# A change to a kernel

A Trainium2 kernel in raw Bass. Each change is traced through the code before it is run; then its result is given, and at the end why.

## The inputs

From the reference program:

~~~python
kernel_name = 'mk_gnn_preln_d2_gnn_r8_c0dd5c'
~~~

The reference program's inputs, by name, type and shape:

~~~text
x: float32 [12500, 96]
src: int32 [400000]
dst: int32 [400000]
edge_attr_32: float32 [400000, 32]
L0_gnn_W0: float32 [2, 96, 96]
L0_gnn_b0: float32 [2, 96]
L0_gnn_W1: float32 [2, 96, 96]
L0_gnn_b1: float32 [2, 96]
L0_gnn_W2: float32 [2, 192, 96]
L0_gnn_b2: float32 [2, 96]
L1_gnn_mW1: float32 [128, 96]
L1_gnn_mb1: float32 [96]
L1_gnn_mW2: float32 [96, 96]
L1_gnn_mb2: float32 [96]
L1_gnn_gW1: float32 [128, 96]
L1_gnn_gb1: float32 [96]
L1_gnn_gW2: float32 [96, 1]
L1_gnn_gb2: float32 [1]
L1_gnn_uW1: float32 [192, 96]
L1_gnn_ub1: float32 [96]
L1_gnn_uW2: float32 [96, 96]
L1_gnn_ub2: float32 [96]
L1_gnn_ln_g: float32 [96]
L1_gnn_ln_b: float32 [96]
~~~

## The kernel

This version passes the check below. Parts that the changes do not touch are left out, as marked.

~~~python
import concourse.bass as bass
from concourse import mybir
from contextlib import ExitStack
F32 = mybir.dt.float32
BF16 = mybir.dt.bfloat16
F16 = mybir.dt.float16
I32 = mybir.dt.int32
ALU = mybir.AluOpType
ACT = mybir.ActivationFunctionType
AX = mybir.AxisListType
N, E, D, ED = 12500, 400000, 96, 32
D1 = D + 1
P = 128
EPS = 1e-5
UNROLL = 5
TPC = 5
CE = TPC * P
NCHUNK = E // CE
NT = E // P
CHUNKS, TILES = NT, 1
BODIES = NCHUNK // UNROLL
WIN_BITS = 5
WIN = 1 << WIN_BITS
ROUNDS_MAX = (N - 1) // WIN + 1
SCRATCH = N + WIN
SB = (N - 1) // P + 1
LAST = N - (SB - 1) * P
DB = P
NBLK = SB
WD = 2
WPB = DB // WD
NPAIR = NBLK // 2
NZ = 24
ND = NBLK - NZ
ZT = 34
ZP = ZT // 2
ZE = ZT * P
ZRUN, ZRUN2 = (8, 8, 1), (9, 8, 0)
NBODY = NZ // 2
G0 = NZ // 2
NG = ND // 2
GR = NG + 1
HR = ND + 1
# ... lines 44 to 49 stand in the diff
TB = 2 * QUAD
HOTS = 2
SIDE = 2
BPB = WPB // TB
PARTS = BPB
PW = TB * WD
WC = WD * SB
EW = P
JC = 50
JB = 10
CB_ROWS = 2 * E + 4 * P
NO_CODE = 4.0e6
ROUND_MAX = (E - 1) // EW + 1
PC = 256
Q3 = 3 * D
HALF = 49
PAD = 1043
NB = 100
BL = 5
GN = NB * BL
GROUPS = N // GN
GBODIES = GROUPS // UNROLL
assert BODIES * NB == N
assert NCHUNK * CE == E and BODIES * UNROLL == NCHUNK and GBODIES * UNROLL * GN == N
RING5, BACK5 = [0, 1, 2, 3, 4], [5, 5, 5, 5, 5]
RING2, BACK2 = [0, 1, 0, 1, 0], [1, 3, 2, 2, 2]
RING3, BACK3 = [0, 1, 2, 0, 1], [2, 2, 5, 3, 3]
CREDIT = 5
def free_at(count, back):
    return count + (CREDIT + 1 - back)
def done_at(count):
    return count + (CREDIT + 1)
def skewed(eng, bodies, before, stages, blocks=(), blocks_before=None):
    most = max(skew for _, skew in [*stages, *blocks])
    peeled = max(1, -(-most // UNROLL))
    def place(first, k, skew):
        back = -(-max(skew - k, 0) // UNROLL)
        return (first - back if back else first), k - skew + UNROLL * back
    def emit(first, k, wanted):
        for stage, skew in blocks:
            j, kk = place(first, k, skew)
            if wanted(skew) and kk == 0 and not (isinstance(j, int) and j == bodies - 1):
                stage(j, j + blocks_before)
        for stage, skew in stages:
            if wanted(skew):
                body, kk = place(first, k, skew)
                total = body + before if before is not None else body
                stage(body * UNROLL + kk, kk, total * UNROLL + kk, total)
    for item in range(peeled * UNROLL):
        emit(item // UNROLL, item % UNROLL, lambda skew: item >= skew)
    with eng.Fori(peeled, bodies) as b:
        for k in range(UNROLL):
            emit(b, k, lambda skew: True)
    for item in range(most):
        emit(bodies + item // UNROLL, item % UNROLL, lambda skew: item < skew)
def gnn(nc, x, src, dst_tiles, dst_rows, edge_t, W0T, b0, W1T, b1, W2, b2, mW1, mb1, mW2T, mb2,
        gW1, gb1, gW2, gb2, uW1, ub1, uW2, ub2, ln_g, ln_b, out,
        rows_h, rows_x1, rows_p, x_mid, extents):
    ctx = ExitStack()
    with ctx:
        def sb(name, shape, dt=F32):
            return ctx.enter_context(nc.sbuf_tensor(name, shape, dt))
        feat = sb("feat", [D1, SCRATCH + NB])
        dense_rounds = sb("dense_rounds", [P, 1], I32)
        rebuilt = sb("rebuilt", [1, 2], I32)
        dst_rel = sb("dst_rel", [P, NCHUNK * TPC])
        start_f = sb("start_f", [1, NCHUNK])
        start_i = sb("start_i", [1, NCHUNK], I32)
        rounds_i = sb("rounds_i", [P, 1], I32)
        rounds_w = sb("rounds_w", [P, 1])
        block_at = sb("block_at", [1, BODIES], I32)
        first_left = sb("first_left", [P, 1], I32)
# ... lines 122 to 129 stand in the diff
        wu_sum = sb("wu_sum", [D1, D])
        uw2 = sb("uw2", [D, D])
        ident_b = sb("ident_b", [D1, D])
        gw2_row = sb("gw2_row", [P, D])
        gb2_half = sb("gb2_half", [P, 1])
        lng_row = sb("lng_row", [NB, D])
        lnb_row = sb("lnb_row", [NB, D])
        eps_wide = sb("eps_wide", [P, 1])
        eps_col = eps_wide[0:NB, :]
        codes_of = sb("codes_of", [P, WC, SIDE], BF16)
        ident_low = sb("ident_low", [P, P], BF16)
        first_edge = sb("first_edge", [P, GR], I32)
        neg_window = sb("neg_window", [P, GR])
        neg_block = sb("neg_block", [P, NZ])
        z_first = sb("z_first", [P, NZ])
        z_now = sb("z_now", [P, NZ])
        z_idx = sb("z_idx", [P, NZ], I32)
        cb = nc.dram_tensor("cb", (CB_ROWS, 2), F32, kind="Internal").ap()
        e0_dram = nc.dram_tensor("e0_dram", (P, JC), I32, kind="Internal").ap()
        e0_flat = e0_dram.rearrange("p c -> (p c)").rearrange("(o e) -> o e", o=1)
        e0f_dram = nc.dram_tensor("e0f_dram", (P, JC), F32, kind="Internal").ap()
        e0f_flat = e0f_dram.rearrange("p c -> (p c)")
        neg_dram = nc.dram_tensor("neg_dram", (P, JC), F32, kind="Internal").ap()
        neg_flat = neg_dram.rearrange("p c -> (p c)").rearrange("(o e) -> o e", o=1)
        idx_dram = nc.dram_tensor("idx_dram", (P, NT), I32, kind="Internal").ap()
        y_rows = nc.dram_tensor("y_rows", (N, D), F32, kind="Internal").ap()
        src_pad = nc.dram_tensor("src_pad", (E + PADS, 1), I32, kind="Internal").ap()
        dst_pad = nc.dram_tensor("dst_pad", (E + PADS, 1), I32, kind="Internal").ap()
        g_rows = nc.dram_tensor("g_rows", (N, Q3), BF16, kind="Internal").ap()
        halves = [(0, HALF), (HALF, SB)]
        blocks_a = [nc.dram_tensor(f"blocks_a{h}", (ND, P, b - a, DB), BF16, kind="Internal").ap()
                    for h, (a, b) in enumerate(halves)]
        def semaphores(own):
            used = []
            def name(n):
                used.append(nc.alloc_semaphore(name=n))
                return used[-1]
            def clear():
                nc.clear_and_free_semaphores(used)
                nc.all_engine_barrier()
            own.callback(clear)
            return (lambda *list_: [name(n) for n in list_]), (lambda n: [name(f"{n}{k}") for k in range(5)])
        passed = ctx.enter_context(nc.semaphore("passed"))
        def hold(eng):
            eng.sem_inc(passed, 1)
        def node_rows(table, g):
            return table[bass.ds(g * GN, GN), :].rearrange("(b p) f -> p b f", p=NB)
        def columns(t, rows, g):
            return t[0:rows, bass.ds(g * GN, GN)]
        def node_norm_first():
            with ExitStack() as own:
                names, slots = semaphores(own)
                def ps(name, shape):
                    return own.enter_context(nc.psum_tensor(name, shape, F32))
                def tmp(name, shape, dt=F32):
                    return own.enter_context(nc.sbuf_tensor(name, shape, dt))
                w0t = tmp("w0t", [D, 2, D1])
                w1t = tmp("w1t", [D, 2, D1])
                mw2t = tmp("mw2t", [D, D1])
# ... lines 189 to 192 left out
                last_row = tmp("last_row", [1, D1])
# ... lines 194 to 212 left out
                p_w = ps("p_w", [D1, 5, 512])
                p_t = ps("n0_pt", [D, 2, 512])
# ... lines 215 to 224 left out
                loads = [(w_pre[0:D, 0:D], mW1[0:D, :]), (w_pre[0:D, D:2 * D], gW1[0:D, :]),
                         (w_pre[D:D1, 0:D], mb1), (w_pre[D:D1, D:2 * D], gb1),
                         (w_edge[:, 0:D], mW1[D:D + ED, :]), (w_edge[:, D:2 * D], gW1[D:D + ED, :]),
                         (wu_self[0:D, :], uW1[0:D, :]), (wu_self[D:D1, :], ub1),
                         (uw1b[:, :], uW1[D:2 * D, :]), (uw2[:, :], uW2), (ident_b[D:D1, :], ub2),
# ... lines 230 to 233 left out
                         (mw2t[:, 0:D], mW2T), (mw2t[:, D:D1], mb2)]
                for i in range(2):
                    loads += [(w0t[:, i, 0:D], W0T[i]), (w0t[:, i, D:D1], b0[i]),
                              (w1t[:, i, 0:D], W1T[i]), (w1t[:, i, D:D1], b1[i]),
                              (w2a[:, i, :], W2[i, 0:D, :]), (w2b[:, i, :], W2[i, D:2 * D, :]),
                              (b2r[:, i, :], b2[i])]
                block = own.enter_context(nc.Block())
# ... lines 241 to 247 left out
                def _(pool):
# ... lines 249 to 261 left out
                    pool.memset(feat[D:D1, :], 1.0).then_inc(ones_done, 1)
# ... lines 263 to 272 left out
                def _(dve):
# ... lines 274 to 276 left out
                    dve.memset(last_row[:, D:D1], 1.0).then_inc(consts, 1)
# ... lines 278 to 284 left out
                    dve.memset(feat[0:D, SCRATCH:SCRATCH + NB], 1.0).then_inc(iota_done, 1)
# ... lines 286 to 311 left out
                    def keep(g, k, count, body):
                        dve.wait_ge(turned, done_at(count))
                        dve.tensor_copy(columns(feat, D, g), p_t[:, RING2[k], 0:GN])\
# ... lines 315 to 340 left out
                    dve.wait_ge(wide, 12)
                    dve.tensor_scalar(widest[:, 3:4], widest[:, 2:3], float(-NB), None, ALU.is_ge)\
                        .then_inc(wide, 1)
                    dve.tensor_scalar(widest[:, 4:5], widest[:, 1:2], 1.0, None, ALU.is_le).then_inc(wide, 1)
                    dve.wait_ge(wide, 14)
                    dve.tensor_tensor(widest[:, 5:6], widest[:, 3:4], widest[:, 4:5], ALU.mult)\
                        .then_inc(wide, 1)
                    dve.wait_ge(wide, 15)
                    dve.tensor_scalar(widest[:, 7:8], widest[:, 5:6], float(BODIES - 1), None, ALU.mult)\
                        .then_inc(wide, 1)
                    dve.tensor_scalar(widest[:, 8:9], widest[:, 1:2], float(BODIES - 1), None, ALU.mult)\
                        .then_inc(wide, 1)
                    dve.tensor_scalar(widest[:, 6:7], widest[:, 5:6], float(-SCRATCH), float(SCRATCH),
                                      ALU.mult, ALU.add).then_inc(wide, 1)
                    dve.wait_ge(wide, 18)
                    dve.tensor_tensor(widest[:, 9:10], widest[:, 8:9], widest[:, 7:8], ALU.subtract)\
                        .then_inc(wide, 1)
                    dve.tensor_copy(first_left[:, :], widest[:, 7:8]).then_inc(wide, 1)
                    dve.tensor_scalar(nodes_f[:, :], nodes_f[:, :], widest[:, 6:7], None, ALU.max)\
                        .then_inc(wide, 1)
                    dve.wait_ge(wide, 21)
                    dve.tensor_copy(left_base[:, :], widest[:, 9:10]).then_inc(wide, 1)
                    dve.tensor_copy(block_at[:, :], nodes_f[0:1, :]).then_inc(wide, 1)
                    dve.wait_ge(wide, 23)
                    dve.wait_ge(tiles_in, 16)
                    dve.tensor_tensor(dst_rel[:, :].rearrange("p (c t) -> p c t", t=TPC),
                                      dst_i.rearrange("p (c t) -> p c t", t=TPC),
                                      starts[:, :].unsqueeze(2).broadcast_to([P, NCHUNK, TPC]),
                                      ALU.subtract).then_inc(rel_done, 1)
                    dve.wait_ge(rel_done, 1)
                @block.scalar
                def _(act):
                    for to, of in loads:
                        act.dma_start(to, of).then_inc(w_in, 16)
                    act.sem_inc(std_done, CREDIT)
                    act.sem_inc(row_done, CREDIT)
                    act.wait_ge(consts, 3)
                    def root(g, k, count, body):
                        act.wait_ge(var_done, count + 1)
                        act.wait_ge(norm_done, free_at(count, BACK5[k]))
                        act.activation(std[:, k, :], mean_var[:, k, :, 1], ACT.Sqrt,
                                       bias=eps_col[:, :]).then_inc(std_done, 1)
                    def relu(g, k, count, body):
                        act.wait_ge(norm_done, done_at(count))
                        act.wait_ge(turned, free_at(count, BACK5[k]))
                        for b in range(BL):
                            i = act.activation(row[:, k, b, :], xin[:, k, b, :], ACT.Relu,
                                               scale=std[:, k, b:b + 1], bias=shift[:, k, b:b + 1])
                        i.then_inc(row_done, 1)
                    skewed(act, GBODIES, None, [(root, 0), (relu, 1)])
# ... lines 391 to 397 stand in the diff
                @block.tensor
                def _(pe):
                    pe.wait_ge(sel_set, 2)
                    pe.sem_inc(turned, CREDIT)
                    def turn(g, k, count, body):
                        pe.wait_ge(row_done, done_at(count))
                        pe.wait_ge(feat_done, free_at(count, BACK2[k]))
                        for b in range(BL):
                            i = pe.transpose(p_t[:, RING2[k], b * NB:(b + 1) * NB], row[:, k, b, :],
                                             ident[0:NB, 0:NB])
                        i.then_inc(turned, 1)
                    skewed(pe, GBODIES, None, [(turn, 0)])
                    pe.wait_ge(w_in, 16 * len(loads))
                    pe.wait_ge(consts, 3)
                    for i in range(2):
                        pe.matmul(p_w[:, i, 0:D], w1t[:, i, :], w2a[:, i, :], start=True, stop=False)
                        pe.matmul(p_w[:, i, 0:D], last_row[:, :], b2r[:, i, :], start=False, stop=True)
                        pe.matmul(p_w[:, 2 + i, 0:D], w0t[:, i, :], w2b[:, i, :], start=True, stop=True)
                    pe.matmul(p_w[:, 4, 0:D], mw2t[:, :], uw1b[:, :], start=True, stop=True).then_inc(w_mul, 1)
        def block_rows(table, j):
            return table[bass.ds(j * NB, NB), :]
        def rounds_of(eng):
            return eng.value_load(rounds_i[0:1, 0:1], min_val=1, max_val=ROUNDS_MAX)
        def left_blocks(eng, stages):
            left = eng.value_load(first_left[0:1, 0:1], min_val=0, max_val=BODIES - 1)
            base = eng.value_load(left_base[0:1, 0:1], min_val=0, max_val=ROUNDS_MAX * (BODIES - 1))
            with eng.Fori(left, BODIES) as j:
                for stage in stages:
                    stage(j, base + j)
        def in_place(stage):
            return lambda j, done: stage(j, done, j * NB)
        def columns_at(eng, reg, j):
            eng.reg_load(reg, block_at[0:1, bass.ds(j, 1)])
            return eng.snap(reg, min_val=0, max_val=SCRATCH)
        def gathered_at(body):
            return body * (16 * TPC) + 16 * TPC
        def edge_tables():
            with ExitStack() as own:
                names, slots = semaphores(own)
                def tmp(name, shape, dt=F32):
                    return own.enter_context(nc.sbuf_tensor(name, shape, dt))
                src_e, dst_e = tmp("src_e", [P, NT], I32), tmp("dst_e", [P, NT + 2], I32)
                pairs = tmp("pairs", [P, NT, 2])
                big = tmp("big", [P, JB * CE])
                his = tmp("his_e", [P, NCHUNK])
                src_r = tmp("src_r", [P - 3, TPC * 5, P], I32)
                idx_t = tmp("idx_t", [P, NT], I32)
                pad = tmp("pad", [P, PAD])
                j_i, j_f, neg = tmp("j_i", [P, JC], I32), tmp("j_f", [P, JC]), tmp("neg", [P, JC])
                chunk_f, chunk_i = tmp("chunk_f", [P, JC]), tmp("chunk_i", [P, JC], I32)
# ... lines 448 to 459 left out
                p_turn = own.enter_context(nc.psum_tensor("e_turn", [P, 2, 512], F32))
                p_first = own.enter_context(nc.psum_tensor("e_first", [P, 2, 512], F32))
                p_sum = own.enter_context(nc.psum_tensor("e_sum", [P, 512], F32))
# ... lines 463 to 477 left out
                block = own.enter_context(nc.Block())
# ... lines 479 to 545 left out
                def _(dve):
# ... lines 547 to 593 left out
                    for h in range(JC // JB):
                        cols = slice(h * JB, (h + 1) * JB)
                        targets = j_f[:, cols].unsqueeze(2)
# ... lines 597 to 601 left out
                        dve.tensor_reduce(below[:, cols], tall[:, :, 0:NCHUNK], AX.X, ALU.add)\
                            .then_inc(e0_step, 1)
                        dve.wait_ge(e0_step, step + 2)
                        dve.tensor_scalar(chunk_f[:, cols], below[:, cols], float(NCHUNK - 1), None,
                                          ALU.min).then_inc(e0_step, 1)
                        dve.wait_ge(e0_step, step + 3)
                        dve.tensor_copy(chunk_i[:, cols], chunk_f[:, cols]).then_inc(chunk_done, 1)
# ... lines 609 to 613 left out
                        dve.tensor_reduce(below[:, cols], tall, AX.X, ALU.add).then_inc(e0_step, 1)
# ... lines 615 to 662 left out
                        .then_inc(most_step, 1)
                    dve.wait_ge(most_step, 7)
                    dve.tensor_scalar(most[:, 3:4], most[:, 2:3], float(ROUND_MAX), None, ALU.add)\
                        .then_inc(most_step, 1)
                    dve.wait_ge(most_step, 8)
                    dve.tensor_copy(dense_rounds[0:1, :], most[:, 3:4]).then_inc(most_step, 1)
                    dve.tensor_scalar(most[:, 4:5], most[:, 3:4], 1.0, None, ALU.is_le).then_inc(most_step, 1)
                    dve.wait_ge(most_step, 10)
                    dve.tensor_scalar(rebuilt[:, 0:1], most[:, 4:5], float(1 - ND), float(ND), ALU.mult,
                                      ALU.add).then_inc(most_step, 1)
                    dve.tensor_scalar(rebuilt[:, 1:2], most[:, 4:5], float(1 - PARTS), float(PARTS), ALU.mult,
                                      ALU.add).then_inc(most_step, 1)
                    dve.wait_ge(most_step, 12)
                    dve.wait_ge(tables_done, 6)
                @block.scalar
                def _(act):
                    act.wait_ge(rows_in, 16)
                    src_f = src_r[:, :, :].bitcast(F32)
                    act.activation(src_f, src_r[:, :, :], ACT.Copy).then_inc(cast_done, 1)
                    for b in range(7):
                        act.wait_ge(turned, b + 1)
                        n = min(4, 25 - 4 * b) * (P - 3)
                        act.activation(idx_t[:, b * 500:b * 500 + n], p_turn[:, b % 2, 0:n], ACT.Copy)\
                            .then_inc(kept, 1)
                @block.tensor
                def _(pe):
                    src_f = src_r[:, :, :].bitcast(F32)
                    pe.wait_ge(cast_done, 1)
                    for b in range(7):
                        if b >= 2:
                            pe.wait_ge(kept, b - 1)
                        for g in range(4 * b, min(4 * b + 4, 25)):
                            col = (g - 4 * b) * (P - 3)
                            i = pe.transpose(p_turn[:, b % 2, col:col + P - 3], src_f[:, g, :],
                                             ident[0:P - 3, 0:P - 3])
                        i.then_inc(turned, 1)
                    pe.wait_ge(viol_done, 1)
                    pe.wait_ge(ones_set, 2)
                    hold(pe)
                    pe.matmul(p_sum[:, 0:1], ones[:, :], viol[:, :], start=True, stop=True)\
                        .then_inc(summed, 1)
                    pe.wait_ge(e0_back, 64)
                    pe.transpose(p_first[:, 0, 0:GR], e0_g[:, :], ident[0:GR, 0:GR])\
                        .then_inc(firsts_turned, 1)
                    pe.wait_ge(most_step, 2)
                    pe.transpose(p_first[0:1, 1, 0:NPAIR], most_g[:, :], ident[0:NPAIR, 0:NPAIR])\
                        .then_inc(most_turned, 1)
        def node_terms(layer, g3):
            with ExitStack() as own:
                names, slots = semaphores(own)
# ... lines 713 to 755 stand in the diff
                    hold(act)
                    for b in range(batches + 1):
                        if b < batches:
# ... lines 759 to 780 stand in the diff
                    dve.memset(g3[:, SB - 1, :], 0.0).then_inc(cleared, 1)
                    for b in range(batches + 1):
                        if b < batches:
                            dve.wait_ge(high_done, b + 1)
# ... lines 785 to 799 stand in the diff
                def _(sp):
                    stored, sent = [0, 0], 0
# ... lines 802 to 818 stand in the diff
                            stored[b % 2] += 16
                    sent += terms_out(batches - 1)
                    sp.wait_ge(rows_out, sent)
                    for k in range(2):
                        sp.wait_ge(own_out[k], stored[k])
        def rounds_dense(eng):
            return eng.value_load(dense_rounds[0:1, 0:1], min_val=1, max_val=ROUND_MAX)
        def hots_of(dve, to_m, to_b, of_codes):
            last = None
            for part, to, width in ((0, to_m, WC), (1, to_b, P)):
                shape = [P, TB // SIDE, width, SIDE]
                last = dve.tensor_tensor(
                    to, codes_of[:, 0:width, :].unsqueeze(1).broadcast_to(shape),
                    of_codes[:, part, :].rearrange("p (g s) -> p g s", s=SIDE).unsqueeze(2).broadcast_to(shape),
                    ALU.is_equal)
            return last
        def quad_counts(pe, p_to, m_of, b_of, half):
            for w in range(QUAD):
                g, s = (half * QUAD + w) // SIDE, w % SIDE
                last = pe.matmul(p_to[:, w, 0:WC], b_of[:, g, :, s], m_of[:, g, :, s], start=True, stop=True)
            return last
        def quad_copied(act, to, p_of):
            return act.activation(to.rearrange("p a (w c) -> p a w c", c=WD),
                                  p_of[:, :, 0:WC].rearrange("p w (a c) -> p a w c", c=WD), ACT.Copy)
        def rows_in(d):
            return LAST if isinstance(d, int) and d == ND - 1 else DB
        def block_half(d, h):
            return blocks_a[h][bass.ds(d, 1), :, :, :].rearrange("o p a c -> p (o a c)")
        def block_of(table, d):
            return table[bass.ds((d + NZ) * DB, rows_in(d)), :]
        def gathered_block(table, z):
            return table[bass.ds(z * DB, DB), :]
        def three_parts(p_z):
            return p_z[:, 0:Q3].rearrange("p (t f) -> p f t", f=D)
        def pair_hots(dve, to, of_rel):
            shape = [P, P, SIDE]
            return dve.tensor_tensor(to, codes_of[:, 0:P, :], of_rel.unsqueeze(1).broadcast_to(shape), ALU.is_equal)
        def pair_sums(pe, p_z, hot, got, j):
            for k in range(SIDE):
                t = SIDE * j + k
                last = pe.matmul(p_z[:, 0:Q3], hot[:, :, k], got[:, t % ZP, :], start=t == 0, stop=t == ZT - 1)
            return last
        def edge_runs(pool, to_src, to_dst, z, rec_in):
            at = bass.IndirectOffsetOnAxis(z_idx[:, z:z + 1], axis=0)
            pool.indirect_dma_start(to_src, None, src_pad, at).then_inc(rec_in, 16)
            pool.indirect_dma_start(to_dst, None, dst_pad, at).then_inc(rec_in, 16)
        def edge_rows(pool, to, of_src, t, sem):
            return pool.indirect_dma_start(to, None, g_rows, bass.IndirectOffsetOnAxis(of_src[:, t:t + 1], axis=0))\
                .then_inc(sem, 16)
        def parts_of(p_y, rows, u):
            return p_y[0:rows, u, 0:Q3].rearrange("p (t f) -> p f t", f=D)
        def first_layer(g3, blk):
            with ExitStack() as own:
                names, slots = semaphores(own)
                tag = "a_"
                def tmp(name, shape, dt=F32):
                    return own.enter_context(nc.sbuf_tensor(tag + name, shape, dt))
# ... lines 876 to 888 left out
                p_build = own.enter_context(nc.psum_tensor(tag + "build", [P, 2, QUAD, PC], F32))
                p_y = own.enter_context(nc.psum_tensor(tag + "y", [DB, 2, 512], F32))
                p_z = own.enter_context(nc.psum_tensor(tag + "z", [DB, 512], F32))
                p_small = own.enter_context(nc.psum_tensor(tag + "small", [P, 512], F32))
# ... lines 893 to 900 left out
                shares = [0] + [-(-SB * q // (QPB - 1)) for q in range(QPB)]
# ... lines 902 to 907 left out
                block = own.enter_context(nc.Block())
# ... lines 909 to 920 left out
                def runs(z):
                    (b, h, part), first = z, sum(ZRUN[0:z[2]])
                    return [(j, (ZP * h + j) % 2) for j in range(first, first + ZRUN[part])]
# ... lines 924 to 956 left out
                def _(sp):
# ... lines 958 to 961 left out
                    def step(r, i, u, builds, dense, chain, more, z):
                        n, v = r * ND + 2 * i + u, 1 - u
                        if dense:
# ... lines 965 to 967 left out
                            for h, (a, b) in enumerate(halves):
# ... lines 969 to 996 left out
                def _(dve):
# ... lines 998 to 1018 left out
                    def z_pair(at, j, slot):
                        dve.wait_ge(z_done, at * ZP + (j + 16))
                        hold(dve)
                        pair_hots(dve, z_hot[:, slot, :, :], z_rel[:, SIDE * j:SIDE * (j + 1)]).then_inc(z_hots, 1)
# ... lines 1023 to 1121 left out
                def _(pe):
# ... lines 1123 to 1128 left out
                    def z_pair(at, j, slot):
# ... lines 1130 to 1135 left out
                        pair_sums(pe, p_z, z_hot[:, slot, :, :], z_got, j).then_inc(z_done, 1)
# ... lines 1137 to 1141 left out
                    def next_codes(r, m, u, turns, z_turns):
# ... lines 1143 to 1147 left out
                        for part in range(2):
                            last = pe.matmul(p_code[:, part * WPB:(part + 1) * WPB], rel[:, part, :],
# ... lines 1150 to 1159 left out
                    def step(r, i, u, builds, dense, chain, more, z):
                        n, v = r * ND + 2 * i + u, 1 - u
                        at = r * NZ + (2 * z[0] + z[1]) if z else None
                        for q in range(QPB):
# ... lines 1164 to 1171 left out
                            if dense:
# ... lines 1173 to 1176 left out
                                for a in range(shares[q], shares[q + 1]):
                                    m = pe.matmul(p_y[:, v, 0:Q3], blk[:, v, a, :], g3[:, a, :],
                                                  start=a == 0, stop=a == SB - 1)
                                    if a == SB - 1:
# ... lines 1181 to 1192 left out
                def _(act):
# ... lines 1194 to 1203 left out
                    def z_keep(at, z):
                        act.wait_ge(z_turned, at + 2)
                        hold(act)
                        act.activation(feat[0:D, bass.ds(z * DB, DB)], pz_turn, ACT.Copy).then_inc(z_kept, 1)
                    def keep_codes(r, m, u):
# ... lines 1209 to 1212 left out
                        act.activation(codes[:, u, :, :],
                                       p_code.rearrange("p (k w) -> p k w", k=2), ACT.Copy)\
# ... lines 1215 to 1223 left out
                    def keep(r, i, u):
# ... lines 1225 to 1228 left out
                        act.activation(feat[0:D, bass.ds((d + NZ) * DB, rows_in(d))], p_turn[:, 0:rows_in(d)],
                                       ACT.Copy).then_inc(kept, 1)
# ... lines 1231 to 1253 left out
        def second_layer(g3, blk):
            with ExitStack() as own:
                names, slots = semaphores(own)
                tag = "b_"
                def tmp(name, shape, dt=F32):
                    return own.enter_context(nc.sbuf_tensor(tag + name, shape, dt))
                y_in, y_sum = tmp("y_in", [DB, 2, D]), tmp("y_sum", [DB, 2, D])
                x_row, mid, row = tmp("x_row", [DB, 2, D]), tmp("mid", [DB, D]), tmp("row", [DB, D])
                pre_row, turned_s = tmp("pre_row", [DB, 2 * D]), tmp("turned_s", [D1, DB])
# ... lines 1263 to 1270 left out
                part = blk[:, 0, :, :].rearrange("p a c -> p (a c)")[:, 0:SB * PW].rearrange("p (a c) -> p a c", c=PW)
                p_y = own.enter_context(nc.psum_tensor(tag + "y", [DB, 2, 512], F32))
                p_turn = own.enter_context(nc.psum_tensor(tag + "turn", [D, 512], F32))
                p_pre = own.enter_context(nc.psum_tensor(tag + "pre", [DB, 512], F32))
                p_build = own.enter_context(nc.psum_tensor(tag + "build", [P, QUAD, PC], F32))
                p_z = own.enter_context(nc.psum_tensor(tag + "z", [DB, 512], F32))
                p_zs = own.enter_context(nc.psum_tensor(tag + "zs", [DB, 512], F32))
# ... lines 1278 to 1283 left out
                z_pre, z_turned_s = tmp("z_pre", [DB, 2 * D]), tmp("z_turned_s", [D1, DB])
                z_stat, z_mv, z_std = tmp("z_stat", [DB, 6]), tmp("z_mv", [DB, 2]), tmp("z_std", [DB, 1])
                z_shift = tmp("z_shift", [DB, 1])
                (y_used, sum_done, stat_done, var_done, std_done, rstd_done, mid_done,
                 mid_out, stat2_done, var2_done, std2_done, rstd2_done, norm_done, row_done, turned,
                 turned_kept, kept, pre_done, pre_kept, pre_out, ones_set, pairs_in, hots, counted, evac,
                 part_out, y_out, e0_in, part_rel) = names(
                    *(tag + n for n in ("y_used", "sum_done", "stat_done", "var_done",
                                        "std_done", "rstd_done", "mid_done", "mid_out", "stat2_done",
# ... lines 1293 to 1307 left out
                block = own.enter_context(nc.Block())
# ... lines 1309 to 1327 left out
                def _(sp):
                    regs = [sp.alloc_register(f"{tag}e0_{k}") for k in range(TB)]
                    sp.sem_inc(part_out, 32)
                    def step(r, i, u, dense, chain, z):
# ... lines 1332 to 1334 left out
                        for h, (a, b) in enumerate(halves):
# ... lines 1336 to 1338 left out
                    def rebuild(r, d, q, m):
# ... lines 1340 to 1352 left out
                        for h, (a, b) in enumerate(halves):
                            sp.dma_start(blocks_a[h][bass.ds(d, 1), :, :, bass.ds(q * PW, PW)]
                                         .rearrange("o p a c -> p (o a) c"), part[:, a:b, :]).then_inc(part_out, 16)
# ... lines 1356 to 1379 left out
                def _(dve):
                    dve.sem_inc(y_used, 2)
                    dve.sem_inc(sum_done, 2)
                    dve.sem_inc(mid_done, 2)
                    dve.sem_inc(norm_done, 1)
                    dve.sem_inc(part_rel, 1)
                    dve.memset(turned_s[D:D1, :], 1.0).then_inc(ones_set, 1)
                    dve.memset(z_turned_s[D:D1, :], 1.0).then_inc(ones_set, 1)
# ... lines 1388 to 1443 left out
                    def step(r, i, u, dense, chain, z):
# ... lines 1445 to 1480 left out
                        dve.scalar_tensor_tensor(out=mid[0:rows, :], in0=y_sum[0:rows, v, :], scalar=std[0:rows, 0:1],
                                                 in1=x_row[0:rows, v, :], op0=ALU.mult, op1=ALU.add)\
                            .then_inc(mid_done, 1)
                        dve.wait_ge(mid_done, n + 2)
# ... lines 1485 to 1522 left out
                def _(pe):
# ... lines 1524 to 1565 left out
                    def step(r, i, u, dense, chain, z):
                        n, half = r * ND + 2 * i + u, r * NG + i
                        at = r * NZ + (2 * z[0] + z[1]) if z else None
                        for a in range(SB):
                            if dense:
# ... lines 1571 to 1575 left out
                                m = pe.matmul(p_y[:, u, 0:Q3], blk[:, u, a, :], g3[:, a, :],
                                              start=a == 0, stop=a == SB - 1)
                                if a == HALF - 1:
                                    m.then_inc(half_done[0], 1)
                                if a == SB - 1:
# ... lines 1581 to 1599 left out
                def _(act):
# ... lines 1601 to 1611 left out
                    def loads(r, i, u):
# ... lines 1613 to 1616 left out
                        act.wait_ge(mid_done, n + 1)
# ... lines 1618 to 1638 left out
                    def z_keep(at, z):
# ... lines 1640 to 1642 left out
                        act.activation(feat[0:D, bass.ds(z * DB, DB)], pz_turn, ACT.Copy)
                        act.activation(z_turned_s[0:D, :], pz_turn, ACT.Copy).then_inc(z_kept, 1)
                    def z_stores(at, z):
# ... lines 1646 to 1654 left out
                        act.activation(z_pre[:, :], pz_pre, ACT.Copy).then_inc(z_pre_kept, 1)
# ... lines 1656 to 1658 left out
                    def step(r, i, u, dense, chain, z):
# ... lines 1660 to 1669 left out
                        act.wait_ge(mid_done, n + 1)
# ... lines 1671 to 1692 left out
                        act.activation(turned_s[0:D, 0:rows], p_turn[:, 0:rows], ACT.Copy).then_inc(turned_kept, 1)
                        act.activation(feat[0:D, bass.ds((d - 1 + NZ) * DB, rows)], p_turn[:, 0:rows],
                                       ACT.Copy).then_inc(kept, 1)
# ... lines 1696 to 1700 left out
                        act.activation(pre_row[0:rows, :], p_pre[0:rows, 0:2 * D], ACT.Copy).then_inc(pre_kept, 1)
# ... lines 1702 to 1704 left out
                        act.wait_ge(mid_done, n + 2)
# ... lines 1706 to 1717 left out
                    def rebuild(r, d, q, m):
                        act.wait_ge(part_out, m * 32 + 32)
                        hold(act)
                        for half in range(2):
                            act.wait_ge(counted, m * 2 + (half + 3))
                            quad_copied(act, part[:, :, half * QW:(half + 1) * QW], p_build[:, :, :])\
                                .then_inc(evac, 1)
                    steps(act, step, rebuild)
        def gated_pass(name, table):
            with ExitStack() as own:
                names, slots = semaphores(own)
                def tmp(n, shape):
                    return own.enter_context(nc.sbuf_tensor(name + n, shape, F32))
                p_edge = own.enter_context(nc.psum_tensor(name + "edge", [P, 3, 1024], F32))
                p_seg = own.enter_context(nc.psum_tensor(name + "seg", [D1, 512], F32))
                p_node = own.enter_context(nc.psum_tensor(name + "node", [P, 512], F32))
                p_hidden, p_y = p_node[0:D, 0:NB], p_node[0:NB, 256:256 + D]
                sums = tmp("sums", [P, SCRATCH + NB])
                idx = own.enter_context(nc.sbuf_tensor(name + "idx", [P, NT], I32))
                got = tmp("got", [P, 5, TPC * 2 * D])
                hot = tmp("hot", [P, 5, TPC, WIN])
                msg = tmp("msg", [P, 5, TPC, D1])
# ... lines 1740 to 1742 left out
                hidden, h_block = tmp("hidden", [D, NB]), tmp("h_block", [D1, NB])
# ... lines 1744 to 1758 left out
                def one_hot(dve, chunk, k):
                    rel = dst_rel[:, bass.ds(chunk * TPC, TPC)].unsqueeze(2).broadcast_to([P, TPC, WIN])
                    cols = window[:, :].unsqueeze(1).broadcast_to([P, TPC, WIN])
                    return dve.tensor_tensor(hot[:, k, :, :], rel, cols, ALU.is_equal)
                def add_window(dve, chunk, p_seg_slot, start_reg):
                    dve.reg_load(start_reg, start_i[0:1, bass.ds(chunk, 1)])
                    start = dve.snap(start_reg, min_val=0, max_val=N)
                    where = sums[0:D1, bass.ds(start, WIN)]
# ... lines 1767 to 1787 left out
                block = own.enter_context(nc.Block())
# ... lines 1789 to 1818 left out
                def _(pe):
# ... lines 1820 to 1825 left out
                    def up(j, done, at):
# ... lines 1827 to 1829 left out
                        pe.matmul(p_hidden, wu_self[:, :], feat[:, bass.ds(at, NB)], start=True, stop=False)
                        pe.matmul(p_hidden, wu_sum[:, :], sums[0:D1, bass.ds(at, NB)], start=False,
# ... lines 1832 to 1870 left out
                def _(act):
# ... lines 1872 to 1875 left out
                    def gelu(j, done, at):
# ... lines 1877 to 1879 left out
                        act.activation(h_block[:, :], feat[:, bass.ds(at, NB)], ACT.Copy)\
# ... lines 1881 to 1905 left out
                def _(dve):
# ... lines 1907 to 1914 left out
                    dve.memset(msg[:, :, :, D:D1], 1.0).then_inc(zeroed, 1)
# ... lines 1916 to 1984 left out
        with ExitStack() as dense:
            g3 = dense.enter_context(nc.sbuf_tensor("g3", [P, SB, Q3], BF16))
            blk = dense.enter_context(nc.sbuf_tensor("blk", [P, 2, SB, DB], BF16))
            node_terms(0, g3)
            first_layer(g3, blk)
            node_terms(1, g3)
            second_layer(g3, blk)
        gated_pass("g_", rows_p)
def kernel(**inputs):
# ... lines 1994 to 2015 left out
    for name, value in laid.items():
        value = np.ascontiguousarray(value)
        arrays[f"in_{name}"] = value
        args.append(nc.dram_tensor(f"in_{name}", value.shape, mybir.dt.from_np(value.dtype),
                                   kind="ExternalInput").ap())
    args.append(nc.dram_tensor("out", (N, D), F32, kind="ExternalOutput").ap())
    for name, shape in (("rows_h", (N, D)), ("rows_x1", (N, D)), ("rows_p", (N, 2 * D)),
                        ("x_mid", (N, D)), ("extents", (2, BODIES, UNROLL))):
        args.append(nc.dram_tensor(name, shape, F32, kind="Internal").ap())
# ... lines 2025 to 2027 left out
~~~

## The check

Each version is built for the chip and then run in the instruction-level simulator with its race detector on. The run must end, and the outputs must be finite and agree with the reference within bounds. A version can fail by a data race, a semaphore race, a deadlock, NaN or inf, wrong values, a read of memory that it has not written, or a refusal by the build. The simulator fills memory that was never written with NaN and refuses most reads of bytes that still belong to an earlier tile.

## Change 1, to the kernel above

~~~diff
--- before.py
+++ after.py
@@ -44,6 +44,7 @@
 ZROUNDS = (E - 1) // ZE + 1
 PADS = 64
 assert NBODY * 6 + 2 == ND and sum(ZRUN) == ZP
+TERMS, TSLOTS = 4, 4
 QUAD = 4
 QPB = WPB // QUAD
 QW = QUAD * WD
@@ -122,8 +123,7 @@
         left_base = sb("left_base", [P, 1], I32)
         ident = sb("ident", [P, P])
         window = sb("window", [P, WIN])
-        wa = sb("wa", [D1, 2, D])
-        wb = sb("wb", [D1, 2, D])
+        wab = sb("wab", [D1, 2, 2 * D])
         w_pre = sb("w_pre", [D1, 2 * D])
         w_edge = sb("w_edge", [ED, 2 * D])
         wu_self = sb("wu_self", [D1, D])
@@ -391,7 +391,8 @@
                     act.wait_ge(w_in, 16 * len(loads))
                     act.mul(gb2_half[:, :], gb2_half[:, :], 0.5).then_inc(halved, 1)
                     act.wait_ge(w_mul, 1)
-                    for n, to in enumerate((wa[:, 0, :], wa[:, 1, :], wb[:, 0, :], wb[:, 1, :], wu_sum[:, :])):
+                    for n, to in enumerate((wab[:, 0, D:2 * D], wab[:, 1, D:2 * D], wab[:, 0, 0:D],
+                                            wab[:, 1, 0:D], wu_sum[:, :])):
                         act.activation(to, p_w[:, n, 0:D], ACT.Copy).then_inc(w_out, 1)
                     act.wait_ge(w_out, 5)
                     act.wait_ge(halved, 1)
@@ -713,43 +714,40 @@
                 tag = f"t{layer}_"
                 def tmp(name, shape, dt=F32):
                     return own.enter_context(nc.sbuf_tensor(tag + name, shape, dt))
-                left = tmp("left", [P, 2, 5, D])
-                own_rows = tmp("own", [P, 2, 5, D])
-                p_g = own.enter_context(nc.psum_tensor(tag + "g", [P, 3, 512], F32))
-                p_s = own.enter_context(nc.psum_tensor(tag + "s", [P, 2, 512], F32))
-                (cleared, made, high_done, left_done, mid_done, low_done, own_made, own_kept, rows_out) = names(
+                left = tmp("left", [P, 2, TERMS, D])
+                own_rows = tmp("own", [P, 2, TERMS, D])
+                p_t = own.enter_context(nc.psum_tensor(tag + "t", [P, TSLOTS, TERMS // 2, 512], F32))
+                (cleared, made, high_done, left_done, mid_done, low_done, own_kept, rows_out) = names(
                     *(tag + n for n in ("cleared", "made", "high_done", "left_done", "mid_done",
-                                        "low_done", "own_made", "own_kept", "rows_out")))
+                                        "low_done", "own_kept", "rows_out")))
                 own_out = [names(tag + f"own_out{k}")[0] for k in range(2)]
-                batches = -(-SB // 5)
+                batches = -(-SB // TERMS)
                 block = own.enter_context(nc.Block())
                 def pieces(b):
-                    n = min(5, SB - 5 * b)
-                    whole = n if 5 * b + n < SB else n - 1
-                    return ([(P, 0, whole)] if whole else []) + ([(LAST, whole, n)] if whole < n else [])
+                    n = min(TERMS, SB - TERMS * b)
+                    if n == TERMS:
+                        return [(P, 0, n)]
+                    return [(P if TERMS * b + i < SB - 1 else LAST, i, i + 1) for i in range(n)]
+                def spread(t):
+                    return t.rearrange("p (k i) f -> p k i f", i=2) if t.shape[1] == TERMS else t
+                def terms(rows, b, first, last, part):
+                    return spread(g3[0:rows, TERMS * b + first:TERMS * b + last, part * D:(part + 1) * D])
+                def fresh(rows, b, first, last, part):
+                    slot = p_t[0:rows, b % TSLOTS, :, 0:4 * D].rearrange("p k (i f) -> p k i f", i=2)
+                    cols = slice(part * D, (part + 1) * D)
+                    return slot[:, :, :, cols] if last - first == TERMS else slot[:, first // 2, first % 2:first % 2 + 1, cols]
                 @block.tensor
                 def _(pe):
                     for b in range(batches):
-                        if b >= 3:
-                            pe.wait_ge(left_done, b - 2)
+                        if b >= TSLOTS:
+                            pe.wait_ge(left_done, b - TSLOTS + 1)
+                            pe.wait_ge(own_kept, b - TSLOTS + 1)
                         for rows, first, last in pieces(b):
                             for i in range(first, last):
-                                at = (5 * b + i) * P
-                                m = pe.matmul(p_g[0:rows, b % 3, i * D:(i + 1) * D],
-                                              feat[:, at:at + rows], wb[:, layer, :], start=True, stop=True)
+                                at = (TERMS * b + i) * P
+                                m = pe.matmul(p_t[0:rows, b % TSLOTS, i // 2, i % 2 * 2 * D:(i % 2 + 1) * 2 * D],
+                                              feat[:, at:at + rows], wab[:, layer, :], start=True, stop=True)
                         m.then_inc(made, 1)
-                        if b >= 2:
-                            pe.wait_ge(own_kept, b - 1)
-                        for rows, first, last in pieces(b):
-                            for i in range(first, last):
-                                at = (5 * b + i) * P
-                                m = pe.matmul(p_s[0:rows, b % 2, i * D:(i + 1) * D],
-                                              feat[:, at:at + rows], wa[:, layer, :], start=True, stop=True)
-                        m.then_inc(own_made, 1)
-                def terms(rows, b, first, last, part):
-                    return g3[0:rows, 5 * b + first:5 * b + last, part * D:(part + 1) * D]
-                def fresh(rows, b, first, last):
-                    return p_g[0:rows, b % 3, first * D:last * D].rearrange("p (i f) -> p i f", f=D)
                 @block.scalar
                 def _(act):
                     act.wait_ge(cleared, 1)
@@ -759,22 +757,20 @@
                             act.wait_ge(made, b + 1)
                             for rows, first, last in pieces(b):
                                 i = act.activation(terms(rows, b, first, last, 0),
-                                                   fresh(rows, b, first, last), ACT.Copy)
+                                                   fresh(rows, b, first, last, 0), ACT.Copy)
                             i.then_inc(high_done, 1)
                         if b >= 1:
                             act.wait_ge(left_done, b)
                             for rows, first, last in pieces(b - 1):
                                 i = act.activation(terms(rows, b - 1, first, last, 1),
-                                                   left[0:rows, (b - 1) % 2, first:last, :], ACT.Copy)
+                                                   spread(left[0:rows, (b - 1) % 2, first:last, :]), ACT.Copy)
                             i.then_inc(mid_done, 1)
                         if b < batches:
-                            act.wait_ge(own_made, b + 1)
                             if b >= 2:
                                 act.wait_ge(own_out[b % 2], 16 * (b // 2))
                             for rows, first, last in pieces(b):
-                                i = act.activation(own_rows[0:rows, b % 2, first:last, :],
-                                                   p_s[0:rows, b % 2, first * D:last * D]
-                                                   .rearrange("p (i f) -> p i f", f=D), ACT.Copy)
+                                i = act.activation(spread(own_rows[0:rows, b % 2, first:last, :]),
+                                                   fresh(rows, b, first, last, 1), ACT.Copy)
                             i.then_inc(own_kept, 1)
                 @block.vector
                 def _(dve):
@@ -785,15 +781,15 @@
                             if b >= 2:
                                 dve.wait_ge(low_done, b - 1)
                             for rows, first, last in pieces(b):
-                                i = dve.tensor_tensor(left[0:rows, b % 2, first:last, :],
-                                                      fresh(rows, b, first, last),
+                                i = dve.tensor_tensor(spread(left[0:rows, b % 2, first:last, :]),
+                                                      fresh(rows, b, first, last, 0),
                                                       terms(rows, b, first, last, 0), ALU.subtract)
                             i.then_inc(left_done, 1)
                         if b >= 1:
                             dve.wait_ge(mid_done, b)
                             for rows, first, last in pieces(b - 1):
                                 i = dve.tensor_tensor(terms(rows, b - 1, first, last, 2),
-                                                      left[0:rows, (b - 1) % 2, first:last, :],
+                                                      spread(left[0:rows, (b - 1) % 2, first:last, :]),
                                                       terms(rows, b - 1, first, last, 1), ALU.subtract)
                             i.then_inc(low_done, 1)
                 @block.sync
@@ -802,17 +798,17 @@
                     def terms_out(b):
                         sp.wait_ge(low_done, b + 1)
                         for rows, first, last in pieces(b):
-                            at = (5 * b + first) * P
+                            at = (TERMS * b + first) * P
                             sp.dma_start(g_rows[at:at + (last - first - 1) * P + rows, :]
                                          .rearrange("(i p) q -> p i q", p=rows),
-                                         g3[0:rows, 5 * b + first:5 * b + last, :]).then_inc(rows_out, 16)
+                                         g3[0:rows, TERMS * b + first:TERMS * b + last, :]).then_inc(rows_out, 16)
                         return 16 * len(pieces(b))
                     for b in range(batches):
                         if b:
                             sent += terms_out(b - 1)
                         sp.wait_ge(own_kept, b + 1)
                         for rows, first, last in pieces(b):
-                            at = (5 * b + first) * P
+                            at = (TERMS * b + first) * P
                             sp.dma_start(y_rows[at:at + (last - first - 1) * P + rows, :]
                                          .rearrange("(i p) f -> p i f", p=rows),
                                          own_rows[0:rows, b % 2, first:last, :]).then_inc(own_out[b % 2], 16)
~~~

### Trace

1. The diff, hunk by hunk.
- Constants: `TERMS, TSLOTS = 4, 4`.
- Weights: `wa` and `wb` ([D1,2,96] each) become `wab` [D1,2,192].
- First pass, ACT: five copies from `p_w` go to `wab` slices and `wu_sum`, each incrementing `w_out`.
- `node_terms` allocations: `left` and `own_rows` shrink from 5 to 4 tiles; `p_g` and `p_s` become `p_t` [P,4,2,512]; `own_made` goes; `pieces`, `spread`, `terms` and `fresh` change.
- PE: one matmul of width 192 per tile, two waits from b = 4 on, one increment of `made`.
- ACT: `own_made` wait removed; operands reshaped.
- DVE: operands reshaped.
- SP: 5 becomes `TERMS` in the row addresses.

2. Weight halves. PE fills `p_w[:, i]` from `w1t`/`w2a` for i = 0, 1 and `p_w[:, 2 + i]` from `w0t`/`w2b`. Formerly n = 0, 1 went to `wa` and n = 2, 3 to `wb`. Now n = 0, 1 go to `wab[:, layer, D:2 * D]` and n = 2, 3 to `wab[:, layer, 0:D]`. Thus columns 0:96 hold the old `wb` and 96:192 the old `wa`. Part 0 of `fresh` feeds the g terms, formerly `wb`; part 1 feeds `own_rows`, formerly `wa`. No swap. `act.wait_ge(w_out, 5)` still matches five increments.

3. Space. `p_t` takes 4·2·512·4 = 16384 bytes per partition, all 8 banks. Every other printed PSUM tensor belongs to an `own` stack of another phase; the level of `gnn` and the `dense` stack hold SBUF only. It fits exactly. In SBUF, `wab` equals `wa` plus `wb`, and the two work tensors shrink.

4. Matmul operands. For i = 3 the output is `p_t[.., 1, 192:384]`; for i = 2 it is `p_t[.., 1, 0:192]`. Width 192 fp32 is 768 bytes, inside one 2 KiB bank. Stationary is `feat[:, at:at+rows]` [97, rows], moving is [97, 192]. Two groups share a bank, each with `start=True, stop=True`. The Trainium skill's PSUM page says such a start clears bits over the bank, not data, and neither group accumulates later, so the first tile's values survive.

5. Batches. SB = 12499 // 128 + 1 = 98, LAST = 12500 − 97·128 = 84. `batches` = 25. For b = 0..23, n = 4 gives `[(128, 0, 4)]`. For b = 24, n = 2: i = 0 has 96 < 97, so rows 128; i = 1 is 97, so rows 84. Every tile 0..97 appears once. SP's last piece starts at 97·128 = 12416 and ends at 12500, inside `g_rows` and `y_rows`. The piece before it is 12288..12416.

6. Views. For a full piece, `fresh` gives [128,2,2,96] with free steps 512, 192, 1. `spread` turns [128,4,96] of `g3`, `left` or `own_rows` into [128,2,2,96], tile 2k + i, matching the PE's `i // 2` and `i % 2`. At b = 24, `first` = 0 gives `slot[:, 0, 0:1, cols]` and `first` = 1 gives `slot[:, 0, 1:2, cols]`, both [rows,1,96], while `spread` leaves shape[1] = 1 alone. At b = 24 nothing touches `k` = 1 of that slot, which this batch does not write. Shapes agree.

7. Is a pattern with three free dimensions legal? The vector `tensor_tensor` in `hots_of` has `[P, TB // SIDE, width, SIDE]` and `quad_copied` uses "p a w c" on ACT, so both forms exist. DVE takes one PSUM input (`fresh`) and one SBUF input (`terms`). A read across two banks is allowed by the Trainium skill's page on advanced engine details. Writes go to SBUF only, so bf16 output is legal.

8. Slot reuse. At b = 4, PE waits `left_done` ≥ 1 and `own_kept` ≥ 1; at b = 13, both ≥ 10; at b = 24, both ≥ 21, which is batch 20, the last user of slot 0. Slot b−4 is read by ACT's high copy, DVE's subtract and ACT's own copy. The subtract waits `high_done`, so `left_done` covers the first two; `own_kept` covers the third. PE cannot overwrite a live slot.

9. Was `own_made` needed? ACT runs `act.wait_ge(made, b + 1)` earlier in the same trip, and now the last matmul of the batch completes both halves. Matmuls complete in program order by the skill's TensorE page, so `made` covers part 1. The missing wait costs nothing.

10. Cycle test. PE produces batches 0..3 freely. ACT high(0) lets DVE do left(0); own(0) needs no left term. ACT trip 1 waits `left_done` ≥ 1, available; mid(0) then frees DVE low(0). DVE left(2) waits `low_done` ≥ 1, which DVE itself made in trip 1 after `mid_done` ≥ 1. At b = 24 ACT waits `own_out[0]` ≥ 192: even batches 0..22 are 12 stores of 16, exactly 192. The odd side needs at most 16·11 at b = 23, from batches 1..21. Trip 25 finishes mid and low of batch 24. No cycle.

11. `left` slots. left(b) overwrites slot b % 2 after `low_done` ≥ b−1, which followed `mid_done` for b−2. Both readers are done. `own_rows` is guarded by `own_out` as counted. Batch 24's two ACT copies increment on the second; ACT is strict FIFO, and this two-piece tail has no same-engine consumer.

12. Bank sharing between readers. Formerly ACT's own copy read `p_s` while DVE read `p_g`, different banks. Now at b = 0 ACT ends high(0), then reads columns 96:192 and 288:384 of banks 0 and 1, while DVE, released by `high_done` ≥ 1, reads columns 0:96 and 192:288 of the same banks. No wait orders own(0) against left(0), and both take hundreds of nanoseconds, so they overlap. The Trainium skill's PSUM page says that two engines reading one bank × quadrant together also collide on silicon. That is a real hardware hazard.

13. Does it fail this check? The bytes are disjoint and both accesses are reads, so no value or byte-level order depends on it. PE writes never overlap either reader of a slot, by steps 8 and 9. Whether the simulator's detector reports a bank conflict between two readers is not shown by the printed code. This stays open, as the one candidate for B.

14. Weighing. Arithmetic, views, counts, space and reuse all close. The riskiest new access is ACT's own copy beside DVE's subtract in one bank; against PE it is closed by `pe.wait_ge(own_kept, b - TSLOTS + 1)`, and against DVE it is only read beside read. A detector of conflicting accesses normally needs a write, so a pass is expected, with a bank conflict at b = 0 as the main alternative.

Verdict before the run: it passes the check (chance of passing: 70 in 100).

### Result

The version failed with a data race.

~~~text
PsumBankConflict: PSUM bank conflict (core 0): DVE READ(t0_t) and the earlier Activation READ(t0_t) both use PSUM bank 0, partitions 0-31, and nothing orders them: the earlier instruction is Activation instruction #197 and engine DVE is only synchronized with Activation instructions through #196.
Prior Instruction I-1407 : ACT Activation out=[dt.float32@t0_own_set:[[768, 128], [1, 384]]] in=[dt.float32@t0_t_set+96:[[4096, 128], [512, 2], [192, 2], [1, 96]], 0, 1, 0] func=ActivationFunctionType.Copy  update:S[t0_own_kept]++1
Current Instruction I-1560 : DVE TensorTensor wait:S[t0_high_done]>=1 out=[dt.float32@t0_left_set:[[768, 128], [1, 384]]] in=[dt.float32@t0_t_set:[[4096, 128], [512, 2], [192, 2], [1, 96]], dt.bfloat16@g3_set:[[28224, 128], [288, 4], [1, 96]]] op=AluOpType.subtract  update:S[t0_left_done]++1
~~~

## Trying a fix

Step 12 found this: I-1407, Activation #197, is own(0) reading `t0_t` from column 96; I-1560 is left(0), whose `t0_high_done>=1` reaches only #196. Step 13 wrongly discounted read beside read. ACT must wait for `left_done` of the same batch before its own copy.

~~~diff
--- before.py
+++ after.py
@@ -769,4 +769,5 @@
                             if b >= 2:
                                 act.wait_ge(own_out[b % 2], 16 * (b // 2))
+                            act.wait_ge(left_done, b + 1)
                             for rows, first, last in pieces(b):
                                 i = act.activation(spread(own_rows[0:rows, b % 2, first:last, :]),
~~~

For every slot the order becomes high, left, own, then PE's reuse, so no two engines share its banks unordered. left(b) needs high(b) and low(b-2), whose mid(b-2) ran in ACT trip b-1, so the wait closes no cycle. The increment for b+1 follows high(b+1), issued after this wait, so the count is safe. No space changes. A later fault hidden by this first stop is the remaining risk. Chance of passing: 90 in 100.

The patched version passed the check.

The run confirms that ordering ACT's own copy behind DVE's subtract removes the conflict; the patched version was not run on a chip. The patch cures the fault and gives up the overlap of those two reads within a batch. "ACT must wait" is too strong: one order between the two reads is needed, and DVE waiting for `own_kept` of the same batch, in place of ACT's wait, would also supply one.

## Why change 1 failed

The rule is that two engines may not access one bank × quadrant at the same time, even reading disjoint columns; the PSUM page named in step 12 states it. Before the change part 1 came from `p_s`, in other banks than `p_g`.

The fault is real on silicon if the reads overlap: the page reports ScalarE-read with VectorE-read raising `PSUM_COLLISION` (status 1004), and colliding readers mostly getting wrong data. This kernel on a chip: not run.

The trace in hindsight. Step 12 had the exact pair. Step 13 left open whether the detector reports it, but discounted it with "both accesses are reads, so no value or byte-level order depends on it", and step 14 added "A detector of conflicting accesses normally needs a write".

Neither claim was checked. The first is false on silicon: the PSUM page measures wrong data from colliding reads. The second is false of this detector, whose message names a READ against a READ; it treats a bank conflict as a byte race, although the page says to guard PSUM by bank × quadrant and not by address.

The printed `fresh` and the position of `i.then_inc(high_done, 1)` already showed the unordered pair. With the page's read-with-read rule, they made a failure the likelier forecast; that the detector reports two reads is shown only by the message.

The counts in steps 3, 5, 8 and 10 hold: 98 tiles, 25 batches, `own_out[0]` at 192, 8 banks, and the slot reuse against PE. Step 8 guards PE against the readers, and never the two readers against each other.

To carry over. When a change packs outputs that two engines read into one PSUM bank, look for an order, by one wait or a chain of waits, between every pair of accesses by different engines to that bank × quadrant, two reads of disjoint columns included.
